# A change to a kernel

A Trainium2 kernel in raw Bass. Each change is traced through the code before it is run; then its result is given, and at the end why.

## The inputs

From the reference program:

~~~python
kernel_name = 'mk_dlrm_tower_d1_rec_r8_3a6445'
~~~

The reference program's inputs, by name, type and shape:

~~~text
dense_ctx: float32 [512, 16]
ids: int32 [512, 39]
tbl_0: float32 [1250, 16]
tbl_1: float32 [1250, 16]
tbl_2: float32 [12500, 16]
tbl_3: float32 [1250, 16]
tbl_4: float32 [125000, 16]
tbl_5: float32 [1250, 16]
tbl_6: float32 [1250, 16]
tbl_7: float32 [12500, 16]
tbl_8: float32 [125000, 16]
tbl_9: float32 [1250, 16]
tbl_10: float32 [125000, 16]
tbl_11: float32 [1000, 16]
tbl_12: float32 [1000, 16]
tbl_13: float32 [125000, 16]
tbl_14: float32 [1000, 16]
tbl_15: float32 [125000, 16]
tbl_16: float32 [1250, 16]
tbl_17: float32 [1250, 16]
tbl_18: float32 [1250, 16]
tbl_19: float32 [125000, 16]
tbl_20: float32 [1250, 16]
tbl_21: float32 [1250, 16]
tbl_22: float32 [12500, 16]
tbl_23: float32 [12500, 16]
tbl_24: float32 [12500, 16]
tbl_25: float32 [12500, 16]
tbl_26: float32 [125000, 16]
tbl_27: float32 [125000, 16]
tbl_28: float32 [1000, 16]
tbl_29: float32 [1000, 16]
tbl_30: float32 [1250, 16]
tbl_31: float32 [125000, 16]
tbl_32: float32 [125000, 16]
tbl_33: float32 [12500, 16]
tbl_34: float32 [1250, 16]
tbl_35: float32 [125000, 16]
tbl_36: float32 [1000, 16]
tbl_37: float32 [12500, 16]
tbl_38: float32 [1250, 16]
W_top1: float32 [272, 512]
b_top1: float32 [512]
W_top2: float32 [512, 256]
b_top2: float32 [256]
W_top3: float32 [256, 1]
L0_rec_W1: float32 [128, 39, 39]
L0_rec_b1: float32 [128]
L0_rec_W2: float32 [128, 128, 39]
L0_rec_b2: float32 [128]
~~~

## The kernel

This version passes the check below.

~~~python
import concourse.bass as bass
from concourse import mybir
from contextlib import ExitStack
TABLES = 39
def build_tower(nc, dense_t, ids, tables, w1_fwd, w1_rev, b1, w2_t, b2, w_top1, b_top1, w_top2,
                b_top2, w_top3, y_out):
    F32, F32R, I32 = mybir.dt.float32, mybir.dt.float32r, mybir.dt.int32
    ALU = mybir.AluOpType
    ACT = mybir.ActivationFunctionType
    AX = mybir.AxisListType.X
    P = 128
    BATCH, FIELDS = ids.shape
    D = tables[0].shape[1]
    S = b1.shape[0]
    BLOCKS = BATCH // P
    TILES = 4
    STEPS_PER_BLOCK = D // TILES
    STEPS = BLOCKS * STEPS_PER_BLOCK
    LEAD = 2
    SHIFTS = (FIELDS + 1) // 2
    PAIRS = FIELDS * SHIFTS
    KS = P // FIELDS
    KR = KS * FIELDS
    KT = -(-SHIFTS // KS)
    k_rows = [min(KR, PAIRS - KR * t) for t in range(KT)]
    WIDE = FIELDS + SHIFTS - 1
    STEP_X0 = FIELDS * TILES
    NS = TILES * P
    PAIR = 2
    GM = 4
    KINDS = "AVAVAAVAAV"
    NG = len(KINDS)
    groups = [(g, min(GM, FIELDS - GM * g)) for g in range(NG)]
    V_GROUPS = [x for x in groups if KINDS[x[0]] == "V"]
    A_GROUPS = [x for x in groups if KINDS[x[0]] == "A"]
    NV, NA = len(V_GROUPS), len(A_GROUPS)
    V_OPS = sum(n for _, n in V_GROUPS)
    ADDS = NA - 2
    V_RING, A_RING = 2, 4
    assert (TILES * NV) % V_RING == 0 and (TILES * NA) % A_RING == 0
    assert KINDS[-1] == "V" and GM * NG >= FIELDS and all(n == GM for _, n in A_GROUPS)
    T_AT = 20
    STAGE_AT = T_AT - 3
    X0T_AT = T_AT + 2
    L1_AT = [11, 14, 18, 21, 25, 28, 32]
    PAIRS_AT = [at - 4 for at in L1_AT]
    RELU_AT = L1_AT[-1] + 1
    LO_AT = RELU_AT + 2
    P1_AT = 3
    FAR0_BY = "VAVVAAA"
    FINISH_AT = [(2, 1), (2, 2), (2, 3), (3, 0), (3, 1)]
    HID1, HID2 = w_top1.shape[1], w_top2.shape[1]
    C1, C2 = HID1 // P, HID2 // P
    DENSE = dense_t.shape[0]
    ctx = ExitStack()
    with ctx:
        def sb(name, shape, dt=F32):
            return ctx.enter_context(nc.sbuf_tensor(name, shape, dt))
        def pb(name, shape):
            return ctx.enter_context(nc.psum_tensor(name, shape, F32))
        def sem(name):
            return ctx.enter_context(nc.semaphore(name))
        ids_sb = sb("ids_sb", [P, BLOCKS * FIELDS], I32)
        ids_blk = sb("ids_blk", [P, FIELDS], I32)
        rows = sb("rows", [P, WIDE * D])
        x0 = sb("x0", [P, STEPS * STEP_X0])
        factors0 = sb("factors0", [P, KT + 1, TILES * KR])
        x0_step = sb("x0_step", [P, STEP_X0])
        x0_t = sb("x0_t", [PAIR * FIELDS, TILES // PAIR, P])
        scratch = nc.dram_tensor("x0_scratch", (WIDE, NS), F32, kind="Internal").ap()
        near = sb("near", [KR, NS])
        far = sb("far", [KR, KT, NS])
        pairs = sb("pairs", [KR, KT, NS])
        ident = sb("ident", [P, P])
        ones = sb("ones", [P, P])
        w1f = sb("w1f", [KR, KT, S])
        w1r = sb("w1r", [KR, KT, S])
        w1s = sb("w1s", [KR, KT, S])
        w2 = sb("w2", [S, FIELDS * S])
        w2_hi = sb("w2_hi", [S, FIELDS * S], F32R)
        w2_lo = sb("w2_lo", [S, FIELDS * S], F32R)
        b1c = sb("b1c", [S, 1])
        b2r = sb("b2r", [P, S])
        x1 = sb("x1", [S, NS])
        x1_hi = sb("x1_hi", [S, NS], F32R)
        x1_lo = sb("x1_lo", [S, NS], F32R)
        prod = sb("prod", [P, NA, GM * S])
        psum_g = sb("psum_g", [P, 2, GM * S])
        acc = sb("acc", [P, 2, 2 * S])
        fold = sb("fold", [P, GM * S])
        total = sb("total", [P, S])
        p1 = sb("p1", [S, STEPS * P])
        p2 = sb("p2", [P, STEPS * S])
        p1_t = sb("p1_t", [S, BATCH])
        p2_n = sb("p2_n", [P, BLOCKS, S])
        p2_t = sb("p2_t", [S, BATCH])
        dense = sb("dense", [DENSE, BATCH])
        wt1 = sb("wt1", [P, 2, HID1])
        wt1_dense = sb("wt1_dense", [DENSE, HID1])
        wt2 = sb("wt2", [P, C1, HID2])
        wt3 = sb("wt3", [P, C2])
        bt1 = sb("bt1", [P, C1])
        bt2 = sb("bt2", [P, C2])
        hid1 = sb("hid1", [P, C1, BATCH])
        hid2 = sb("hid2", [P, C2, BATCH])
        y_sb = sb("y_sb", [1, BATCH])
        yv = [pb(f"yv{i}", [P, GM * S]) for i in range(V_RING)]
        ya = [pb(f"ya{i}", [P, GM * S]) for i in range(A_RING)]
        x0_ps = pb("x0_ps", [PAIR * FIELDS, TILES // PAIR * P])
        x1_ps = pb("x1_ps", [P, NS])
        far0_banks = yv + ya
        ids_in = sem("ids_in")
        w1_in = sem("w1_in")
        w2_in = sem("w2_in")
        bias_in = sem("bias_in")
        mlp_in = sem("mlp_in")
        ones_set = sem("ones_set")
        ident_set = sem("ident_set")
        ids_staged = sem("ids_staged")
        rows_in = sem("rows_in")
        x0_ready = sem("x0_ready")
        w1_fold = sem("w1_fold")
        w2_hi_set = sem("w2_hi_set")
        w2_lo_set = sem("w2_lo_set")
        wrap_set = sem("wrap_set")
        near0_laid = sem("near0_laid")
        far0_laid_a = sem("far0_laid_a")
        far0_laid_v = sem("far0_laid_v")
        near0_full = sem("near0_full")
        near0_set = sem("near0_set")
        far0_full = sem("far0_full")
        x0_staged = sem("x0_staged")
        x0t_full = sem("x0t_full")
        x0t_set = sem("x0t_set")
        scratch_in = sem("scratch_in")
        factors_in = sem("factors_in")
        pairs_done = sem("pairs_done")
        l1_done = sem("l1_done")
        x1_done = sem("x1_done")
        hi_done = sem("hi_done")
        lo_done = sem("lo_done")
        p1_done = sem("p1_done")
        ya_full = sem("ya_full")
        yv_full = sem("yv_full")
        prod_done = sem("prod_done")
        added = sem("added")
        macs = sem("macs")
        fold_a = sem("fold_a")
        fold_b = sem("fold_b")
        fold_c = sem("fold_c")
        fold_d = sem("fold_d")
        p2_done = sem("p2_done")
        p_sums = sem("p_sums")
        p2t_full = sem("p2t_full")
        p2t_set = sem("p2t_set")
        h1_full = sem("h1_full")
        h1_set = sem("h1_set")
        h2_full = sem("h2_full")
        h2_set = sem("h2_set")
        y_full = sem("y_full")
        y_set = sem("y_set")
        y_stored = sem("y_stored")
        def factor0_rows(shift, n):
            return bass.AP(rows, (shift or 0) * D, [[WIDE * D, P], [1, TILES], [0 if shift is None else D, n],
                                                    [D, FIELDS]])
        def factor0_slot(slot, n):
            return factors0[:, slot, :].rearrange("p (q j m) -> p q j m", q=TILES, j=KS)[:, :, 0:n, :]
        def x0_scalar(i, q, m):
            return x0[:, bass.ds(i * STEP_X0 + (m * TILES + q), 1)]
        def w2_cols(w, g, n):
            return w[:, GM * g * S:(GM * g + n) * S]
        block = ctx.enter_context(nc.Block())
        @block.sync
        def _(sp):
            sp.dma_start(ids_sb[:].rearrange("p (k f) -> p k f", f=FIELDS),
                         ids.rearrange("(k p) f -> p k f", p=P)).then_inc(ids_in, 16)
            full = KR * (KT - 1)
            for dst, src in ((w1f, w1_fwd), (w1r, w1_rev)):
                sp.dma_start(dst[:, 0:KT - 1, :],
                             src[0:full, :].rearrange("(t p) s -> p t s", p=KR)).then_inc(w1_in, 16)
                sp.dma_start(dst[0:k_rows[-1], KT - 1, :], src[full:PAIRS, :]).then_inc(w1_in, 16)
            sp.dma_start(b1c[:], b1.rearrange("(s a) -> s a", a=1)).then_inc(bias_in, 16)
            sp.dma_start(b2r[:], b2.partition_broadcast(P)).then_inc(bias_in, 16)
            sp.dma_start(w2[:], w2_t).then_inc(w2_in, 16)
            sp.dma_start(dense[:], dense_t).then_inc(mlp_in, 16)
            sp.dma_start(wt1[:], w_top1[0:2 * P, :].rearrange("(k p) n -> p k n", p=P)).then_inc(mlp_in, 16)
            sp.dma_start(wt1_dense[:], w_top1[2 * P:2 * P + DENSE, :]).then_inc(mlp_in, 16)
            sp.dma_start(wt2[:], w_top2.rearrange("(k p) n -> p k n", p=P)).then_inc(mlp_in, 16)
            sp.dma_start(wt3[:], w_top3).then_inc(mlp_in, 16)
            sp.dma_start(bt1[:], b_top1).then_inc(mlp_in, 16)
            sp.dma_start(bt2[:], b_top2).then_inc(mlp_in, 16)
            def spread_factors(i):
                sp.wait_ge(x0t_set, i)
                for r in range(PAIR):
                    to = scratch.rearrange("f (j r b) -> f j r b", r=PAIR, b=P)[:, :, r, :]
                    of = x0_t[r * FIELDS:(r + 1) * FIELDS]
                    sp.dma_start(to[0:FIELDS], of).then_inc(scratch_in, 16)
                    sp.dma_start(to[FIELDS:WIDE], of[0:WIDE - FIELDS]).then_inc(scratch_in, 16)
                sp.wait_ge(scratch_in, i * (32 * PAIR))
                sp.wait_ge(l1_done, i)
                for j in range(KS):
                    part = slice(j * FIELDS, (j + 1) * FIELDS)
                    n = len(range(j, SHIFTS, KS))
                    src = bass.AP(scratch.tensor, j * NS, [[NS, FIELDS], [KS * NS, n], [1, NS]])
                    sp.dma_start(near[part, :], scratch[0:FIELDS, :]).then_inc(factors_in, 16)
                    sp.dma_start(far[part, 0:n, :], src).then_inc(factors_in, 16)
            with nc.sync.Fori(1, STEPS) as i:
                spread_factors(i)
            sp.wait_ge(y_set, 1)
            sp.dma_start(y_out.rearrange("b a -> a b"), y_sb[:]).then_inc(y_stored, 16)
            sp.wait_ge(y_stored, 16)
        @block.gpsimd
        def _(pool):
            def stage_ids(blk):
                nc.gpsimd.tensor_copy(ids_blk[:], ids_sb[:, bass.ds(blk * FIELDS, FIELDS)]).then_inc(ids_staged, 1)
                pool.wait_ge(ids_staged, blk + 1)
            def gather(fields):
                for f in fields:
                    nc.gpsimd.indirect_dma_start(
                        out=rows[:, f * D:(f + 1) * D], out_offset=None, in_=tables[f],
                        in_offset=bass.IndirectOffsetOnAxis(ap=ids_blk[:, f:f + 1], axis=0)).then_inc(rows_in, 16)
            def spread_x0(blk):
                pool.wait_ge(rows_in, (blk + 1) * (16 * FIELDS))
                n = STEPS_PER_BLOCK * STEP_X0
                nc.gpsimd.tensor_copy(
                    x0[:, bass.ds(blk * n, n)].rearrange("p (k f t) -> p k f t", k=STEPS_PER_BLOCK, t=TILES),
                    rows[:, 0:FIELDS * D].rearrange("p (f k t) -> p k f t", k=STEPS_PER_BLOCK, t=TILES)
                ).then_inc(x0_ready, STEPS_PER_BLOCK)
            def add_tile(i, q, fields=()):
                tile = i * TILES + q
                out = psum_g[:, q % 2, :]
                for j in range(ADDS):
                    pool.wait_ge(prod_done, tile * NA + (j + 2))
                    if j == 0:
                        if not (isinstance(i, int) and i == 0 and q < 2):
                            pool.wait_ge(fold_a, tile - 1)
                        before = prod[:, 0, :]
                    else:
                        pool.wait_ge(added, tile * ADDS + j)
                        before = out
                    nc.gpsimd.tensor_tensor(out, before, prod[:, j + 1, :], ALU.add).then_inc(added, 1)
                    gather(fields[j::ADDS])
            def steps_and_block(steps, blk, fields):
                tiles, n = len(steps) * TILES, len(fields)
                for k, i in enumerate(steps):
                    for q in range(TILES):
                        at = k * TILES + q
                        add_tile(i, q, fields[at * n // tiles:(at + 1) * n // tiles])
                spread_x0(blk)
            pool.wait_ge(ids_in, 16)
            stage_ids(0)
            gather(range(FIELDS))
            nc.gpsimd.memset(ones[:], 1.0).then_inc(ones_set, 1)
            pool.wait_ge(ones_set, 1)
            nc.gpsimd.affine_select(out=ident[:], in_=ones[:], compare_op=ALU.is_equal, fill=0.0, base=0,
                                    pattern=[[-1, P]], channel_multiplier=1).then_inc(ident_set, 1)
            spread_x0(0)
            pool.wait_ge(x0_ready, STEPS_PER_BLOCK)
            pool.wait_ge(x0_staged, 1)
            pool.wait_ge(near0_laid, 1)
            pool.wait_ge(far0_laid_a, FAR0_BY.count("A"))
            pool.wait_ge(far0_laid_v, FAR0_BY.count("V"))
            stage_ids(1)
            gather(range(FIELDS // 2))
            steps_and_block(range(STEPS_PER_BLOCK - LEAD), 1, range(FIELDS // 2, FIELDS))
            with nc.gpsimd.Fori(2, BLOCKS) as blk:
                pool.wait_ge(x0_ready, blk * STEPS_PER_BLOCK)
                stage_ids(blk)
                first = blk * STEPS_PER_BLOCK - (STEPS_PER_BLOCK + LEAD)
                steps_and_block([first + k for k in range(STEPS_PER_BLOCK)], blk, range(FIELDS))
            with nc.gpsimd.Fori(STEPS - STEPS_PER_BLOCK - LEAD, STEPS) as i:
                for q in range(TILES):
                    add_tile(i, q)
        @block.tensor
        def _(pe):
            def transpose_factor0(bank, slot, n):
                for q in range(TILES):
                    last = nc.tensor.transpose(bank[0:n, q * P:(q + 1) * P],
                                               factors0[:, slot, q * KR:q * KR + n], ident[:])
                return last
            def transpose_x0(i):
                pe.wait_ge(x0_staged, i)
                if not (isinstance(i, int) and i == 1):
                    pe.wait_ge(x0t_set, i - 1)
                n = PAIR * FIELDS
                for j in range(TILES // PAIR):
                    last = nc.tensor.transpose(x0_ps[0:n, j * P:(j + 1) * P], x0_step[:, j * n:(j + 1) * n], ident[:])
                last.then_inc(x0t_full, 1)
            def layer1(i, t):
                pe.wait_ge(pairs_done, i * KT + (t + 1))
                if t == 0 and not (isinstance(i, int) and i == 0):
                    pe.wait_ge(x1_done, i)
                n = k_rows[t]
                last = nc.tensor.matmul(x1_ps[:], w1s[0:n, t, :], pairs[0:n, t, :],
                                        start=(t == 0), stop=(t == KT - 1))
                if t == KT - 1:
                    last.then_inc(l1_done, 1)
            def layer2(i, q, g, n):
                tile = i * TILES + q
                static = isinstance(i, int)
                if KINDS[g] == "V":
                    k = V_GROUPS.index((g, n))
                    if not (static and tile * NV + k < V_RING):
                        back = k - V_RING
                        done = sum(m for _, m in V_GROUPS[:back % NV + 1]) + (back // NV) * V_OPS
                        pe.wait_ge(macs, tile * V_OPS + done)
                    bank, full = yv[(q * NV + k) % V_RING], yv_full
                else:
                    k = A_GROUPS.index((g, n))
                    if not (static and tile * NA + k < A_RING):
                        pe.wait_ge(prod_done, tile * NA + (k - A_RING + 1))
                    bank, full = ya[(q * NA + k) % A_RING], ya_full
                out = bank[:, 0:n * S]
                hi, lo = x1_hi[:, q * P:(q + 1) * P], x1_lo[:, q * P:(q + 1) * P]
                nc.tensor.matmul(out, hi, w2_cols(w2_hi, g, n), start=True, stop=False)
                nc.tensor.matmul(out, hi, w2_cols(w2_lo, g, n), start=False, stop=False)
                nc.tensor.matmul(out, lo, w2_cols(w2_hi, g, n), start=False, stop=True).then_inc(full, 1)
            def step(i, ahead):
                for q in range(TILES):
                    if q == 0:
                        pe.wait_ge(lo_done, i * 2 + 1)
                    if q == TILES - 1:
                        pe.wait_ge(lo_done, i * 2 + 2)
                    for g, n in groups:
                        layer2(i, q, g, n)
                        at = q * NG + g
                        if ahead > 1 and at == T_AT:
                            transpose_x0(i + 2)
                        if ahead > 0 and at in L1_AT:
                            layer1(i + 1, L1_AT.index(at))
            pe.wait_ge(ident_set, 1)
            pe.wait_ge(near0_laid, 1)
            transpose_factor0(x1_ps, KT, KR).then_inc(near0_full, 1)
            pe.wait_ge(w1_fold, 2)
            for t in range(KT):
                if FAR0_BY[t] == "V":
                    pe.wait_ge(far0_laid_v, FAR0_BY[:t + 1].count("V"))
                else:
                    pe.wait_ge(far0_laid_a, FAR0_BY[:t + 1].count("A"))
                if t >= len(far0_banks):
                    pe.wait_ge(pairs_done, t - len(far0_banks) + 1)
                transpose_factor0(far0_banks[t % len(far0_banks)], t, k_rows[t]).then_inc(far0_full, 1)
                if t == 2:
                    transpose_x0(1)
                if t == 3:
                    pe.wait_ge(near0_set, 1)
                if t >= 3:
                    layer1(0, t - 3)
            for t in range(KT - 3, KT):
                layer1(0, t)
            pe.wait_ge(w2_hi_set, 1)
            pe.wait_ge(w2_lo_set, 1)
            step(0, 2)
            with nc.tensor.Fori(1, STEPS - 2) as i:
                step(i, 2)
            step(STEPS - 2, 1)
            step(STEPS - 1, 0)
            pe.wait_ge(mlp_in, 16 * 7)
            pe.wait_ge(p_sums, 2)
            for k in range(BLOCKS):
                last = nc.tensor.transpose(x1_ps[:, k * P:(k + 1) * P], p2_n[:, k, :], ident[:])
            last.then_inc(p2t_full, 1)
            for c in range(C1):
                cols = slice(c * P, (c + 1) * P)
                nc.tensor.matmul(ya[c][:], wt1[:, 0, cols], p1_t[:], start=True, stop=False)
                nc.tensor.matmul(ya[c][:], wt1_dense[:, cols], dense[:], start=False, stop=False)
                pe.wait_ge(p2t_set, 1)
                nc.tensor.matmul(ya[c][:], wt1[:, 1, cols], p2_t[:], start=False, stop=True).then_inc(h1_full, 1)
            for k in range(C1):
                pe.wait_ge(h1_set, k + 1)
                for c in range(C2):
                    last = nc.tensor.matmul(yv[c][:], wt2[:, k, c * P:(c + 1) * P], hid1[:, k, :],
                                            start=(k == 0), stop=(k == C1 - 1))
                    if k == C1 - 1:
                        last.then_inc(h2_full, 1)
            for k in range(C2):
                pe.wait_ge(h2_set, k + 1)
                last = nc.tensor.matmul(x1_ps[0:1, :], wt3[:, k:k + 1], hid2[:, k, :],
                                        start=(k == 0), stop=(k == C2 - 1))
            last.then_inc(y_full, 1)
        @block.scalar
        def _(act):
            def stage_x0(i):
                if isinstance(i, int) and i == 1:
                    act.wait_ge(rows_in, 16 * FIELDS)
                    of = rows[:, 0:FIELDS * D].rearrange("p (f d) -> p f d", d=D)[:, :, TILES:2 * TILES]
                else:
                    act.wait_ge(x0_ready, i + 1)
                    act.wait_ge(x0t_full, i - 1)
                    of = x0[:, bass.ds(i * STEP_X0, STEP_X0)].rearrange("p (f t) -> p f t", t=TILES)
                nc.scalar.copy(x0_step[:].rearrange("p (t f) -> p f t", t=TILES), of).then_inc(x0_staged, 1)
            def copy_x0t(i):
                act.wait_ge(x0t_full, i)
                if not (isinstance(i, int) and i == 1):
                    act.wait_ge(scratch_in, (i - 1) * (32 * PAIR))
                    act.wait_ge(factors_in, (i - 1) * (32 * KS))
                nc.scalar.copy(x0_t[:].rearrange("p j b -> p (j b)"), x0_ps[:]).then_inc(x0t_set, 1)
            def relu_x1(i):
                act.wait_ge(l1_done, i + 1)
                if not (isinstance(i, int) and i == 0):
                    act.wait_ge(lo_done, i * 2)
                    act.wait_ge(p1_done, i)
                nc.scalar.activation(x1[:], x1_ps[:], ACT.Relu, bias=b1c[:, 0:1]).then_inc(x1_done, 1)
            def split_hi(i, part):
                cols = slice(0, NS - P) if part == 0 else slice(NS - P, NS)
                act.wait_ge(x1_done, i + 1)
                if not (isinstance(i, int) and i == 0):
                    act.wait_ge(yv_full, i * (TILES * NV) - (NV if part == 0 else 0))
                nc.scalar.copy(x1_hi[:, cols], x1[:, cols]).then_inc(hi_done, 1)
            def products(i, q, k):
                g, n = A_GROUPS[k]
                tile = i * TILES + q
                act.wait_ge(ya_full, tile * NA + (k + 1))
                if not (isinstance(i, int) and tile == 0):
                    if k <= ADDS:
                        act.wait_ge(added, (tile - 1) * ADDS + max(k, 1))
                    else:
                        act.wait_ge(fold_a, tile)
                bank = ya[(q * NA + k) % A_RING]
                for j in range(n):
                    last = nc.scalar.activation(prod[:, k, j * S:(j + 1) * S], bank[:, j * S:(j + 1) * S],
                                                ACT.Copy, scale=x0_scalar(i, q, GM * g + j))
                last.then_inc(prod_done, 1)
            def step(i, ahead):
                for q in range(TILES):
                    for g, n in groups:
                        if KINDS[g] == "A":
                            products(i, q, A_GROUPS.index((g, n)))
                        at = q * NG + g
                        if ahead > 1 and at == STAGE_AT:
                            stage_x0(i + 2)
                        if ahead > 1 and at == X0T_AT:
                            copy_x0t(i + 2)
                        if ahead > 0 and at == RELU_AT:
                            relu_x1(i + 1)
                            split_hi(i + 1, 0)
                if ahead > 0:
                    split_hi(i + 1, 1)
            act.wait_ge(w2_in, 16)
            nc.scalar.copy(w2_hi[:], w2[:]).then_inc(w2_hi_set, 1)
            act.wait_ge(rows_in, 16 * FIELDS)
            nc.scalar.copy(factor0_slot(KT, KS), factor0_rows(None, KS)).then_inc(near0_laid, 1)
            act.wait_ge(wrap_set, 1)
            for t in range(KT):
                if FAR0_BY[t] == "A":
                    n = k_rows[t] // FIELDS
                    nc.scalar.copy(factor0_slot(t, n), factor0_rows(KS * t, n)).then_inc(far0_laid_a, 1)
                if t == 1:
                    act.wait_ge(near0_full, 1)
                    nc.scalar.copy(near[:], x1_ps[0:KR, :]).then_inc(near0_set, 1)
                    stage_x0(1)
                if t == KT - 2:
                    copy_x0t(1)
            act.wait_ge(bias_in, 32)
            relu_x1(0)
            split_hi(0, 0)
            split_hi(0, 1)
            act.wait_ge(x0_ready, 1)
            step(0, 2)
            with nc.scalar.Fori(1, STEPS - 2) as i:
                step(i, 2)
            step(STEPS - 2, 1)
            step(STEPS - 1, 0)
            act.wait_ge(p2t_full, 1)
            nc.scalar.copy(p2_t[:], x1_ps[:]).then_inc(p2t_set, 1)
            act.wait_ge(mlp_in, 16 * 7)
            for c in range(C1):
                act.wait_ge(h1_full, c + 1)
                nc.scalar.activation(hid1[:, c, :], ya[c][:], ACT.Relu, bias=bt1[:, c:c + 1]).then_inc(h1_set, 1)
            for c in range(C2):
                act.wait_ge(h2_full, c + 1)
                nc.scalar.activation(hid2[:, c, :], yv[c][:], ACT.Relu, bias=bt2[:, c:c + 1]).then_inc(h2_set, 1)
            act.wait_ge(y_full, 1)
            nc.scalar.copy(y_sb[:], x1_ps[0:1, :]).then_inc(y_set, 1)
        @block.vector
        def _(dve):
            def multiply_pairs(i, t):
                n = k_rows[t]
                if isinstance(i, int) and i == 0:
                    if t == 0:
                        dve.wait_ge(near0_set, 1)
                    dve.wait_ge(far0_full, t + 1)
                    far_t = far0_banks[t % len(far0_banks)][0:n, :]
                else:
                    if t == 0:
                        dve.wait_ge(factors_in, i * (32 * KS))
                        dve.wait_ge(l1_done, i)
                    far_t = far[0:n, t, :]
                nc.vector.tensor_tensor(pairs[0:n, t, :], near[0:n, :], far_t, ALU.mult).then_inc(pairs_done, 1)
            def split_lo(i, part):
                cols = slice(0, NS - P) if part == 0 else slice(NS - P, NS)
                dve.wait_ge(hi_done, i * 2 + (part + 1))
                nc.vector.tensor_tensor(x1_lo[:, cols], x1[:, cols], x1_hi[:, cols], ALU.subtract).then_inc(lo_done, 1)
            def sum_x1(i):
                dve.wait_ge(x1_done, i + 1)
                nc.vector.tensor_reduce(p1[:, bass.ds(i * P, P)], x1[:].rearrange("s (q b) -> s b q", b=P),
                                        AX, ALU.add).then_inc(p1_done, 1)
            def mac_group(i, q, k, first):
                g, n = V_GROUPS[k]
                tile = i * TILES + q
                dve.wait_ge(yv_full, tile * NV + (k + 1))
                bank = yv[(q * NV + k) % V_RING]
                for j in range(n):
                    op = sum(m for _, m in V_GROUPS[:k]) + j
                    half = acc[:, q % 2, (op % 2) * S:(op % 2 + 1) * S]
                    y = bank[:, j * S:(j + 1) * S]
                    x = x0_scalar(i, q, GM * g + j)
                    if op == 0:
                        nc.vector.scalar_tensor_tensor(out=half, in0=y, scalar=x, in1=b2r[:], op0=ALU.mult,
                                                       op1=ALU.add).then_inc(macs, 1)
                    elif op == 1:
                        nc.vector.tensor_scalar(half, y, x, None, ALU.mult).then_inc(macs, 1)
                    else:
                        dve.wait_ge(macs, tile * V_OPS + (op - 1))
                        nc.vector.scalar_tensor_tensor(out=half, in0=y, scalar=x, in1=half, op0=ALU.mult,
                                                       op1=ALU.add).then_inc(macs, 1)
                    if (k, j) in FINISH_AT and not (first and q == 0):
                        part = FINISH_AT.index((k, j))
                        if q > 0:
                            finish_tile(i, q - 1, part)
                        else:
                            finish_tile(i - 1, TILES - 1, part)
            def finish_tile(i, q, part):
                tile = i * TILES + q
                begun = isinstance(i, int) and tile == 0
                if part == 0:
                    dve.wait_ge(added, (tile + 1) * ADDS)
                    dve.wait_ge(prod_done, (tile + 1) * NA)
                    if not begun:
                        dve.wait_ge(fold_d, tile)
                    nc.vector.tensor_tensor(fold[:], psum_g[:, q % 2, :], prod[:, NA - 1, :], ALU.add).then_inc(fold_a, 1)
                if part == 1:
                    dve.wait_ge(fold_a, tile + 1)
                    nc.vector.tensor_tensor(fold[:, 0:2 * S], fold[:, 0:2 * S], fold[:, 2 * S:4 * S], ALU.add).then_inc(fold_b, 1)
                if part == 2:
                    dve.wait_ge(fold_b, tile + 1)
                    dve.wait_ge(macs, (tile + 1) * V_OPS)
                    nc.vector.tensor_tensor(fold[:, 0:2 * S], fold[:, 0:2 * S], acc[:, q % 2, :], ALU.add).then_inc(fold_c, 1)
                if part == 3:
                    dve.wait_ge(fold_c, tile + 1)
                    if not begun:
                        dve.wait_ge(p2_done, tile)
                    nc.vector.tensor_tensor(total[:], fold[:, 0:S], fold[:, S:2 * S], ALU.add).then_inc(fold_d, 1)
                if part == 4:
                    dve.wait_ge(fold_d, tile + 1)
                    out = p2[:, bass.ds(i * S, S)]
                    if q == 0:
                        nc.vector.tensor_scalar(out, total[:], 0.0, None, ALU.max).then_inc(p2_done, 1)
                    else:
                        dve.wait_ge(p2_done, tile)
                        nc.vector.scalar_tensor_tensor(out=out, in0=total[:], scalar=0.0, in1=out, op0=ALU.max,
                                                       op1=ALU.add).then_inc(p2_done, 1)
            def step(i, first, ahead):
                for q in range(TILES):
                    for g, n in groups:
                        if KINDS[g] == "V":
                            mac_group(i, q, V_GROUPS.index((g, n)), first)
                        at = q * NG + g
                        if at == P1_AT:
                            sum_x1(i)
                        if ahead > 0 and at in PAIRS_AT:
                            multiply_pairs(i + 1, PAIRS_AT.index(at))
                        if ahead > 0 and at == LO_AT:
                            split_lo(i + 1, 0)
                if ahead > 0:
                    split_lo(i + 1, 1)
            dve.wait_ge(w1_in, 16 * 4)
            nc.vector.tensor_tensor(w1s[:, 0:KT - 1, :], w1f[:, 0:KT - 1, :], w1r[:, 0:KT - 1, :],
                                    ALU.add).then_inc(w1_fold, 1)
            dve.wait_ge(w1_fold, 1)
            nc.vector.tensor_copy(w1s[0:FIELDS, 0, :], w1f[0:FIELDS, 0, :])
            nc.vector.tensor_tensor(w1s[0:k_rows[-1], KT - 1, :], w1f[0:k_rows[-1], KT - 1, :],
                                    w1r[0:k_rows[-1], KT - 1, :], ALU.add).then_inc(w1_fold, 1)
            dve.wait_ge(w2_hi_set, 1)
            nc.vector.tensor_tensor(w2_lo[:], w2[:], w2_hi[:], ALU.subtract).then_inc(w2_lo_set, 1)
            dve.wait_ge(bias_in, 32)
            dve.wait_ge(rows_in, 16 * FIELDS)
            nc.vector.tensor_copy(rows[:, FIELDS * D:WIDE * D],
                                  rows[:, 0:(WIDE - FIELDS) * D]).then_inc(wrap_set, 1)
            dve.wait_ge(wrap_set, 1)
            for t in range(KT):
                if FAR0_BY[t] == "V":
                    n = k_rows[t] // FIELDS
                    nc.vector.tensor_copy(factor0_slot(t, n), factor0_rows(KS * t, n)).then_inc(far0_laid_v, 1)
            for t in range(KT):
                multiply_pairs(0, t)
            split_lo(0, 0)
            split_lo(0, 1)
            dve.wait_ge(x0_ready, 1)
            step(0, True, 1)
            with nc.vector.Fori(1, STEPS - 1) as i:
                step(i, False, 1)
            step(STEPS - 1, False, 0)
            for part in range(len(FINISH_AT)):
                finish_tile(STEPS - 1, TILES - 1, part)
            dve.wait_ge(p1_done, STEPS)
            nc.vector.tensor_reduce(p1_t[:].rearrange("s (k b) -> s k b", b=P),
                                    p1[:].rearrange("s (k j b) -> s k b j", k=BLOCKS, b=P),
                                    AX, ALU.add).then_inc(p_sums, 1)
            dve.wait_ge(p2_done, STEPS * TILES)
            nc.vector.tensor_reduce(p2_n[:], p2[:].rearrange("p (k j s) -> p k s j", k=BLOCKS, s=S),
                                    AX, ALU.add).then_inc(p_sums, 1)
def kernel(**inputs):
    import numpy as np
    import concourse.bacc as bacc
    from concourse import mybir as mb
    from concourse.bass_utils import run_bass_kernel_spmd
    fields = TABLES
    shifts = (fields + 1) // 2
    m = np.tile(np.arange(fields), shifts)
    far = (m + np.repeat(np.arange(shifts), fields)) % fields
    w1 = np.asarray(inputs["L0_rec_W1"])
    def columns(a):
        return np.asarray(a).reshape(-1, 128).T
    arrays = {
        "dense_t": np.asarray(inputs["dense_ctx"]).T,
        "ids": inputs["ids"],
        **{f"tbl_{f}": inputs[f"tbl_{f}"] for f in range(fields)},
        "w1_fwd": w1[:, m, far].T,
        "w1_rev": w1[:, far, m].T,
        "b1": inputs["L0_rec_b1"],
        "w2_t": np.asarray(inputs["L0_rec_W2"]).transpose(1, 2, 0).reshape(128, -1),
        "b2": inputs["L0_rec_b2"],
        "w_top1": inputs["W_top1"], "b_top1": columns(inputs["b_top1"]),
        "w_top2": inputs["W_top2"], "b_top2": columns(inputs["b_top2"]),
        "w_top3": columns(inputs["W_top3"]),
    }
    arrays = {k: np.ascontiguousarray(a) for k, a in arrays.items()}
    batch = arrays["ids"].shape[0]
    nc = bacc.Bacc("TRN2", target_bir_lowering=False, num_devices=1)
    aps = {k: nc.dram_tensor(k, a.shape, mb.dt.from_np(a.dtype), kind="ExternalInput").ap() for k, a in arrays.items()}
    tables = [aps.pop(f"tbl_{f}") for f in range(fields)]
    y_out = nc.dram_tensor("y_out", (batch, 1), mb.dt.float32, kind="ExternalOutput").ap()
    build_tower(nc, tables=tables, y_out=y_out, **aps)
    result = run_bass_kernel_spmd(nc, [arrays], core_ids=[0])
    return result.results[0]["y_out"]
~~~

## The check

Each version is built for the chip and then run in the instruction-level simulator with its race detector on. The run must end, and the outputs must be finite and agree with the reference within bounds. A version can fail by a data race, a semaphore race, a deadlock, NaN or inf, wrong values, a read of memory that it has not written, or a refusal by the build. The simulator fills memory that was never written with NaN and refuses most reads of bytes that still belong to an earlier tile. The race detector takes semaphore waits and drains, with what follows from them, as order. Queue order serves between TensorE's matmuls and transposes, except in the row-tile case below; on another engine it does not order a compute instruction's write after an earlier compute instruction's read, whatever the distance. It also counts as data races, when nothing orders them, two engines on one PSUM bank and 32-partition quadrant, reads included; two matmuls from different row tiles of one tiling mode into one bank and quadrant; and two Pool instructions in which different Q7 cores both read or both write the same 16 partitions, the cores being counted from each operand's start partition. A wait on an engine's compute instruction covers its earlier compute instructions. Most reads of SBUF or PSUM bytes last written under another tensor's name are refused, padding included.

## Change 1, to the kernel above

~~~diff
--- before.py
+++ after.py
@@ -49,9 +49,17 @@
     P1_AT = 3
     FAR0_BY = "VAVVAAA"
     FINISH_AT = [(2, 1), (2, 2), (2, 3), (3, 0), (3, 1)]
+    MLP_AT = [6, 9, 12, 15, 18, 22, 26, 30]
+    RELUS_AT = [at + 2 for at in MLP_AT]
+    LAST_MLP_AT = 34
+    P1_SUM_AT, P2_SUM_AT = 5, 2
     HID1, HID2 = w_top1.shape[1], w_top2.shape[1]
     C1, C2 = HID1 // P, HID2 // P
     DENSE = dense_t.shape[0]
+    assert len(MLP_AT) == 1 + C1 + C2 + 1
+    LAST = slice((BLOCKS - 1) * P, BLOCKS * P)
+    FRONT = slice(0, (BLOCKS - 1) * P)
+    NF = (BLOCKS - 1) * P
     ctx = ExitStack()
     with ctx:
         def sb(name, shape, dt=F32):
@@ -92,7 +100,7 @@
         p1 = sb("p1", [S, STEPS * P])
         p2 = sb("p2", [P, STEPS * S])
         p1_t = sb("p1_t", [S, BATCH])
-        p2_n = sb("p2_n", [P, BLOCKS, S])
+        p2_n = sb("p2_n", [P, BLOCKS - 1, S])
         p2_t = sb("p2_t", [S, BATCH])
         dense = sb("dense", [DENSE, BATCH])
         wt1 = sb("wt1", [P, 2, HID1])
@@ -106,7 +114,7 @@
         y_sb = sb("y_sb", [1, BATCH])
         yv = [pb(f"yv{i}", [P, GM * S]) for i in range(V_RING)]
         ya = [pb(f"ya{i}", [P, GM * S]) for i in range(A_RING)]
-        x0_ps = pb("x0_ps", [PAIR * FIELDS, TILES // PAIR * P])
+        x0_ps = pb("x0_ps", [P, NS])
         x1_ps = pb("x1_ps", [P, NS])
         far0_banks = yv + ya
         ids_in = sem("ids_in")
@@ -150,13 +158,18 @@
         fold_c = sem("fold_c")
         fold_d = sem("fold_d")
         p2_done = sem("p2_done")
-        p_sums = sem("p_sums")
+        p1_summed = sem("p1_summed")
+        p2_summed = sem("p2_summed")
         p2t_full = sem("p2t_full")
         p2t_set = sem("p2t_set")
         h1_full = sem("h1_full")
         h1_set = sem("h1_set")
+        h1_last_a = sem("h1_last_a")
+        h1_last_v = sem("h1_last_v")
         h2_full = sem("h2_full")
         h2_set = sem("h2_set")
+        h2_last_a = sem("h2_last_a")
+        h2_last_v = sem("h2_last_v")
         y_full = sem("y_full")
         y_set = sem("y_set")
         y_stored = sem("y_stored")
@@ -206,7 +219,7 @@
                     sp.dma_start(far[part, 0:n, :], src).then_inc(factors_in, 16)
             with nc.sync.Fori(1, STEPS) as i:
                 spread_factors(i)
-            sp.wait_ge(y_set, 1)
+            sp.wait_ge(y_set, 2)
             sp.dma_start(y_out.rearrange("b a -> a b"), y_sb[:]).then_inc(y_stored, 16)
             sp.wait_ge(y_stored, 16)
         @block.gpsimd
@@ -315,6 +328,79 @@
                 nc.tensor.matmul(out, hi, w2_cols(w2_hi, g, n), start=True, stop=False)
                 nc.tensor.matmul(out, hi, w2_cols(w2_lo, g, n), start=False, stop=False)
                 nc.tensor.matmul(out, lo, w2_cols(w2_hi, g, n), start=False, stop=True).then_inc(full, 1)
+            def hidden1(out, c, rows_of, start, stop):
+                for k, (w, x) in enumerate(rows_of):
+                    last = nc.tensor.matmul(out, w[:, c * P:(c + 1) * P], x, start=start and k == 0,
+                                            stop=stop and k == len(rows_of) - 1)
+                return last
+            def front_mlp(u):
+                if u == 0:
+                    pe.wait_ge(p2_summed, 1)
+                    pe.wait_ge(x1_done, STEPS)
+                    for k in range(BLOCKS - 1):
+                        last = nc.tensor.transpose(x1_ps[:, k * P:(k + 1) * P], p2_n[:, k, :], ident[:])
+                    last.then_inc(p2t_full, 1)
+                elif u <= C1:
+                    c = u - 1
+                    if c == 0:
+                        pe.wait_ge(mlp_in, 16 * 7)
+                        pe.wait_ge(p1_summed, 1)
+                        pe.wait_ge(p2t_set, 1)
+                        pe.wait_ge(x0t_set, STEPS - 1)
+                    if c >= 2:
+                        pe.wait_ge(h1_set, c - 1)
+                    hidden1((x0_ps, x1_ps)[c % 2][:, 0:NF], c,
+                            ((wt1[:, 0, :], p1_t[:, FRONT]), (wt1_dense, dense[:, FRONT]),
+                             (wt1[:, 1, :], p2_t[:, FRONT])), True, True).then_inc(h1_full, 1)
+                elif u <= C1 + C2:
+                    c = u - 1 - C1
+                    if c == 0:
+                        pe.wait_ge(h1_set, C1)
+                    for k in range(C1):
+                        last = nc.tensor.matmul((x0_ps, x1_ps)[c % 2][:, 0:NF], wt2[:, k, c * P:(c + 1) * P],
+                                                hid1[:, k, FRONT], start=(k == 0), stop=(k == C1 - 1))
+                    last.then_inc(h2_full, 1)
+                else:
+                    pe.wait_ge(h2_set, C2)
+                    for k in range(C2):
+                        last = nc.tensor.matmul(x0_ps[0:1, 0:NF], wt3[:, k:k + 1], hid2[:, k, FRONT],
+                                                start=(k == 0), stop=(k == C2 - 1))
+                    last.then_inc(y_full, 1)
+            def last_mlp_begun():
+                for c in range(C1):
+                    hidden1(x1_ps[:, c * P:(c + 1) * P], c,
+                            ((wt1[:, 0, :], p1_t[:, LAST]), (wt1_dense, dense[:, LAST])), c == 0, False)
+                pe.wait_ge(y_set, 1)
+                pe.wait_ge(p2_done, (STEPS - 1) * TILES)
+                for i in range(STEPS - STEPS_PER_BLOCK, STEPS - 1):
+                    nc.tensor.matmul(x0_ps[:, 0:P], p2[:, i * S:(i + 1) * S], ident[:],
+                                     start=(i == STEPS - STEPS_PER_BLOCK), stop=False)
+            def last_mlp():
+                pe.wait_ge(p2_done, STEPS * TILES)
+                nc.tensor.matmul(x0_ps[:, 0:P], p2[:, (STEPS - 1) * S:STEPS * S], ident[:], start=False,
+                                 stop=True).then_inc(p2t_full, 1)
+                pe.wait_ge(p2t_set, 2)
+                for c in range(C1):
+                    hidden1(x1_ps[:, c * P:(c + 1) * P], c, ((wt1[:, 1, :], p2_t[:, LAST]),), False,
+                            True).then_inc(h1_full, 1)
+                for k in range(C1):
+                    if k % 2 == 0:
+                        pe.wait_ge(h1_last_a, k // 2 + 1)
+                    else:
+                        pe.wait_ge(h1_last_v, k // 2 + 1)
+                    for c in range(C2):
+                        last = nc.tensor.matmul(ya[c][:, 0:P], wt2[:, k, c * P:(c + 1) * P], hid1[:, k, LAST],
+                                                start=(k == 0), stop=(k == C1 - 1))
+                        if k == C1 - 1:
+                            last.then_inc(h2_full, 1)
+                for k in range(C2):
+                    if k % 2 == 0:
+                        pe.wait_ge(h2_last_a, k // 2 + 1)
+                    else:
+                        pe.wait_ge(h2_last_v, k // 2 + 1)
+                    last = nc.tensor.matmul(yv[0][0:1, 0:P], wt3[:, k:k + 1], hid2[:, k, LAST],
+                                            start=(k == 0), stop=(k == C2 - 1))
+                last.then_inc(y_full, 1)
             def step(i, ahead):
                 for q in range(TILES):
                     if q == 0:
@@ -328,6 +414,10 @@
                             transpose_x0(i + 2)
                         if ahead > 0 and at in L1_AT:
                             layer1(i + 1, L1_AT.index(at))
+                        if ahead == 0 and at in MLP_AT:
+                            front_mlp(MLP_AT.index(at))
+                        if ahead == 0 and at == LAST_MLP_AT:
+                            last_mlp_begun()
             pe.wait_ge(ident_set, 1)
             pe.wait_ge(near0_laid, 1)
             transpose_factor0(x1_ps, KT, KR).then_inc(near0_full, 1)
@@ -355,29 +445,7 @@
                 step(i, 2)
             step(STEPS - 2, 1)
             step(STEPS - 1, 0)
-            pe.wait_ge(mlp_in, 16 * 7)
-            pe.wait_ge(p_sums, 2)
-            for k in range(BLOCKS):
-                last = nc.tensor.transpose(x1_ps[:, k * P:(k + 1) * P], p2_n[:, k, :], ident[:])
-            last.then_inc(p2t_full, 1)
-            for c in range(C1):
-                cols = slice(c * P, (c + 1) * P)
-                nc.tensor.matmul(ya[c][:], wt1[:, 0, cols], p1_t[:], start=True, stop=False)
-                nc.tensor.matmul(ya[c][:], wt1_dense[:, cols], dense[:], start=False, stop=False)
-                pe.wait_ge(p2t_set, 1)
-                nc.tensor.matmul(ya[c][:], wt1[:, 1, cols], p2_t[:], start=False, stop=True).then_inc(h1_full, 1)
-            for k in range(C1):
-                pe.wait_ge(h1_set, k + 1)
-                for c in range(C2):
-                    last = nc.tensor.matmul(yv[c][:], wt2[:, k, c * P:(c + 1) * P], hid1[:, k, :],
-                                            start=(k == 0), stop=(k == C1 - 1))
-                    if k == C1 - 1:
-                        last.then_inc(h2_full, 1)
-            for k in range(C2):
-                pe.wait_ge(h2_set, k + 1)
-                last = nc.tensor.matmul(x1_ps[0:1, :], wt3[:, k:k + 1], hid2[:, k, :],
-                                        start=(k == 0), stop=(k == C2 - 1))
-            last.then_inc(y_full, 1)
+            last_mlp()
         @block.scalar
         def _(act):
             def stage_x0(i):
@@ -394,7 +462,8 @@
                 if not (isinstance(i, int) and i == 1):
                     act.wait_ge(scratch_in, (i - 1) * (32 * PAIR))
                     act.wait_ge(factors_in, (i - 1) * (32 * KS))
-                nc.scalar.copy(x0_t[:].rearrange("p j b -> p (j b)"), x0_ps[:]).then_inc(x0t_set, 1)
+                nc.scalar.copy(x0_t[:].rearrange("p j b -> p (j b)"),
+                               x0_ps[0:PAIR * FIELDS, 0:TILES // PAIR * P]).then_inc(x0t_set, 1)
             def relu_x1(i):
                 act.wait_ge(l1_done, i + 1)
                 if not (isinstance(i, int) and i == 0):
@@ -421,6 +490,37 @@
                     last = nc.scalar.activation(prod[:, k, j * S:(j + 1) * S], bank[:, j * S:(j + 1) * S],
                                                 ACT.Copy, scale=x0_scalar(i, q, GM * g + j))
                 last.then_inc(prod_done, 1)
+            def front_mlp(u):
+                bank = (x0_ps, x1_ps)[(u - 1) % 2]
+                if u == 0:
+                    act.wait_ge(p2t_full, 1)
+                    nc.scalar.copy(p2_t[:, FRONT], x1_ps[:, 0:NF]).then_inc(p2t_set, 1)
+                elif u <= C1:
+                    c = u - 1
+                    act.wait_ge(h1_full, c + 1)
+                    nc.scalar.activation(hid1[:, c, FRONT], bank[:, 0:NF], ACT.Relu,
+                                         bias=bt1[:, c:c + 1]).then_inc(h1_set, 1)
+                elif u <= C1 + C2:
+                    c = u - 1 - C1
+                    act.wait_ge(h2_full, c + 1)
+                    nc.scalar.activation(hid2[:, c, FRONT], bank[:, 0:NF], ACT.Relu,
+                                         bias=bt2[:, c:c + 1]).then_inc(h2_set, 1)
+                else:
+                    act.wait_ge(y_full, 1)
+                    nc.scalar.copy(y_sb[:, FRONT], x0_ps[0:1, 0:NF]).then_inc(y_set, 1)
+            def last_mlp():
+                act.wait_ge(p2t_full, 2)
+                nc.scalar.copy(p2_t[:, LAST], x0_ps[:, 0:P]).then_inc(p2t_set, 1)
+                for c in range(0, C1, 2):
+                    act.wait_ge(h1_full, C1 + c + 1)
+                    nc.scalar.activation(hid1[:, c, LAST], x1_ps[:, c * P:(c + 1) * P], ACT.Relu,
+                                         bias=bt1[:, c:c + 1]).then_inc(h1_last_a, 1)
+                for c in range(0, C2, 2):
+                    act.wait_ge(h2_full, C2 + c + 1)
+                    nc.scalar.activation(hid2[:, c, LAST], ya[c][:, 0:P], ACT.Relu,
+                                         bias=bt2[:, c:c + 1]).then_inc(h2_last_a, 1)
+                act.wait_ge(y_full, 2)
+                nc.scalar.copy(y_sb[:, LAST], yv[0][0:1, 0:P]).then_inc(y_set, 1)
             def step(i, ahead):
                 for q in range(TILES):
                     for g, n in groups:
@@ -434,6 +534,8 @@
                         if ahead > 0 and at == RELU_AT:
                             relu_x1(i + 1)
                             split_hi(i + 1, 0)
+                        if ahead == 0 and at in RELUS_AT:
+                            front_mlp(RELUS_AT.index(at))
                 if ahead > 0:
                     split_hi(i + 1, 1)
             act.wait_ge(w2_in, 16)
@@ -461,17 +563,7 @@
                 step(i, 2)
             step(STEPS - 2, 1)
             step(STEPS - 1, 0)
-            act.wait_ge(p2t_full, 1)
-            nc.scalar.copy(p2_t[:], x1_ps[:]).then_inc(p2t_set, 1)
-            act.wait_ge(mlp_in, 16 * 7)
-            for c in range(C1):
-                act.wait_ge(h1_full, c + 1)
-                nc.scalar.activation(hid1[:, c, :], ya[c][:], ACT.Relu, bias=bt1[:, c:c + 1]).then_inc(h1_set, 1)
-            for c in range(C2):
-                act.wait_ge(h2_full, c + 1)
-                nc.scalar.activation(hid2[:, c, :], yv[c][:], ACT.Relu, bias=bt2[:, c:c + 1]).then_inc(h2_set, 1)
-            act.wait_ge(y_full, 1)
-            nc.scalar.copy(y_sb[:], x1_ps[0:1, :]).then_inc(y_set, 1)
+            last_mlp()
         @block.vector
         def _(dve):
             def multiply_pairs(i, t):
@@ -550,6 +642,15 @@
                         dve.wait_ge(p2_done, tile)
                         nc.vector.scalar_tensor_tensor(out=out, in0=total[:], scalar=0.0, in1=out, op0=ALU.max,
                                                        op1=ALU.add).then_inc(p2_done, 1)
+            def last_mlp():
+                for c in range(1, C1, 2):
+                    dve.wait_ge(h1_full, C1 + c + 1)
+                    nc.vector.tensor_scalar(hid1[:, c, LAST], x1_ps[:, c * P:(c + 1) * P], bt1[:, c:c + 1], 0.0,
+                                            ALU.add, ALU.max).then_inc(h1_last_v, 1)
+                for c in range(1, C2, 2):
+                    dve.wait_ge(h2_full, C2 + c + 1)
+                    nc.vector.tensor_scalar(hid2[:, c, LAST], ya[c][:, 0:P], bt2[:, c:c + 1], 0.0,
+                                            ALU.add, ALU.max).then_inc(h2_last_v, 1)
             def step(i, first, ahead):
                 for q in range(TILES):
                     for g, n in groups:
@@ -562,6 +663,17 @@
                             multiply_pairs(i + 1, PAIRS_AT.index(at))
                         if ahead > 0 and at == LO_AT:
                             split_lo(i + 1, 0)
+                        if ahead == 0 and at == P1_SUM_AT:
+                            dve.wait_ge(p1_done, STEPS)
+                            nc.vector.tensor_reduce(p1_t[:].rearrange("s (k b) -> s k b", b=P),
+                                                    p1[:].rearrange("s (k j b) -> s k b j", k=BLOCKS, b=P),
+                                                    AX, ALU.add).then_inc(p1_summed, 1)
+                        if ahead == 0 and at == P2_SUM_AT:
+                            front = slice(0, (BLOCKS - 1) * STEPS_PER_BLOCK * S)
+                            dve.wait_ge(p2_done, (BLOCKS - 1) * STEPS_PER_BLOCK * TILES)
+                            nc.vector.tensor_reduce(p2_n[:], p2[:, front].rearrange("p (k j s) -> p k s j",
+                                                                                    k=BLOCKS - 1, s=S),
+                                                    AX, ALU.add).then_inc(p2_summed, 1)
                 if ahead > 0:
                     split_lo(i + 1, 1)
             dve.wait_ge(w1_in, 16 * 4)
@@ -593,13 +705,7 @@
             step(STEPS - 1, False, 0)
             for part in range(len(FINISH_AT)):
                 finish_tile(STEPS - 1, TILES - 1, part)
-            dve.wait_ge(p1_done, STEPS)
-            nc.vector.tensor_reduce(p1_t[:].rearrange("s (k b) -> s k b", b=P),
-                                    p1[:].rearrange("s (k j b) -> s k b j", k=BLOCKS, b=P),
-                                    AX, ALU.add).then_inc(p_sums, 1)
-            dve.wait_ge(p2_done, STEPS * TILES)
-            nc.vector.tensor_reduce(p2_n[:], p2[:].rearrange("p (k j s) -> p k s j", k=BLOCKS, s=S),
-                                    AX, ALU.add).then_inc(p_sums, 1)
+            last_mlp()
 def kernel(**inputs):
     import numpy as np
     import concourse.bacc as bacc
~~~

### Trace

1. Hunks, in order.
 - Constants: `MLP_AT`, `RELUS_AT`, `LAST_MLP_AT`, `P1_SUM_AT`, `P2_SUM_AT`, the slices `LAST`/`FRONT`, and `NF`.
 - `p2_n` shrinks to `BLOCKS - 1` slabs. `x0_ps` grows from [78, 256] to [P, NS].
 - Semaphores: `p_sums` is replaced by `p1_summed` and `p2_summed`. `h1_last_a/v` and `h2_last_a/v` are added.
 - Sync: waits `y_set` 2.
 - TensorE: `front_mlp`, `last_mlp_begun` and `last_mlp` on `x0_ps`, `x1_ps`, `ya`, `yv[0]`. The old tail goes.
 - ScalarE: `copy_x0t` reads a slice, `front_mlp` and `last_mlp` are added, and the old tail with its `mlp_in` wait goes.
 - VectorE: `last_mlp` is added, and both sums move inside the last step.

2. Sizes. The old `ya[c][:]` (512 columns) took `p1_t[:]`, so BATCH = 512 and BLOCKS = 4. S = 128 from the host reshape. The old tail used `ya[c]` for c < C1 (at most 4) and `yv[c]` for c < C2 (at most 2), and the new assert gives C1 + C2 = 6, so C1 = 4 and C2 = 2. FRONT is 0:384, LAST is 384:512, NF = 384. PSUM: 2 + 4 + 1 + 1 tensors, each 512 fp32 = 2 KiB, gives 16 KiB, exactly the eight banks. SBUF does not grow. The build closes on space.

3. VectorE sums. At at = 2 of the last step the wait is `p2_done` 12·STEPS_PER_BLOCK. Tiles finished by then number 4(STEPS-1) - 1 = 16·SPB - 5, enough for SPB of 2 or more. The read covers columns of the first three blocks, which later `finish_tile` calls do not write. At at = 5 the wait is `p1_done` STEPS. `sum_x1(STEPS-1)` was issued at at = 3, so it is met. Does PE stall before feeding it? PE blocks on `p2_summed` only at at = 6, after group 1 is issued, and VectorE needs only that group for at = 2. Closed.

4. Front, u = 0. PE waits `x1_done` STEPS, so the last relu read of `x1_ps` is over, then transposes three slabs. ScalarE at at = 8 first does products of group 8, which needs `fold_a` of the previous tile. VectorE makes it at group 6, fed by PE before its at = 6 stop. Then ScalarE copies `x1_ps[:, 0:NF]` and raises `p2t_set` to 1. PE needs that at at = 9. No cycle.

5. Front, u = 1 to 4. c = 0 goes to `x0_ps` after `x0t_set` STEPS-1 (copies run for i = 1..STEPS-1, total STEPS-1). c = 1 goes to `x1_ps`, whose last reader is covered by `p2t_set`. c = 2 waits `h1_set` 1 and c = 3 waits 2, each covering the earlier read of its bank. ScalarE's `bank = (x0_ps, x1_ps)[(u - 1) % 2]` matches, since u - 1 = c. Each group starts with `start=True` and stops at its third matmul.

6. Front, u = 5 to 7. u = 5 waits `h1_set` 4 and writes `x0_ps`. u = 6 writes `x1_ps`, free by the same wait. ScalarE picks indices 4 % 2 = 0 and 5 % 2 = 1, which match. u = 7 waits `h2_set` 2 and writes row 0 of `x0_ps`. ScalarE's turns at 24, 28, 32 each follow the PE turns at 22, 26, 30 and precede the next one. The removed ScalarE `mlp_in` wait: `bt1` is read after `h1_full` 1, and PE raised that only after `mlp_in` 112, so the order carries over.

7. `last_mlp_begun`, at = 34. Four column ranges of `x1_ps` are opened with `start` only for c = 0, k = 0. Does c = 1 add to stale data? The Trainium skill's PSUM page says the first flagged matmul clears the written-bits of the whole 2 KiB bank over the quadrants written, so unflagged first writes to disjoint columns overwrite. Correct values. `x1_ps`'s last reader (u = 6) is covered by `h2_set` 2. `x0_ps` waits `y_set` 1, raised by ScalarE at at = 32. `p2_done` (STEPS-1)·4 is met during tile q = 0, when the previous step's last tile finishes. `p2` times `ident` gives the transpose, summed over the block's steps.

8. `last_mlp`, first part. PE waits `p2_done` STEPS·4, adds the last slab and raises `p2t_full` to 2. ScalarE copies 128 columns and raises `p2t_set` to 2. PE then runs, with no wait between trips:
 `for c in range(C1): hidden1(x1_ps[:, c * P:(c + 1) * P], c, ..., False, True).then_inc(h1_full, 1)`.
 `h1_full` stood at 4 from the front, so c = 0 raises 5, c = 1 raises 6, c = 2 raises 7, c = 3 raises 8.

9. Readers. ScalarE: `act.wait_ge(h1_full, C1 + c + 1)`, that is 5 for c = 0, then it reads `x1_ps[:, 0:128]`. PE's c = 1 matmul writes `x1_ps[:, 128:256]`. Does anything order the two? ScalarE's wait of 5 covers only c = 0. PE's next wait after the loop is `h1_last_a` 1, which comes after all four matmuls. Nothing orders the read against c = 1, 2 and 3. All four ranges lie in one 512-column fp32 tensor, one 2 KiB bank, over all 128 partitions, so the quadrants coincide too. The PSUM page counts disjoint columns of one bank and quadrant as a collision between a TensorE write and an engine read.

10. Second pair in the same place. VectorE: `dve.wait_ge(h1_full, C1 + c + 1)`, that is 6 for c = 1, then `tensor_scalar` reads `x1_ps[:, 128:256]`. PE's c = 2 and c = 3 writes are unordered with it, and so is ScalarE's read of columns 0:128 or 256:384. The check counts reads against reads on one bank and quadrant. `h1_last_a` and `h1_last_v` are waited on only by PE, so neither reader waits for the other. This is unordered on any schedule.

11. The rest. Hidden layer two writes `ya[0]` and `ya[1]`, separate banks, one reader each. ScalarE's older reads of `ya` precede its `h1_last_a` increment, so PE's wait covers them. `h2_full` goes 2 to 3 and 4, matching `C2 + c + 1`. `yv[0]` is written after `h1_last_v`, which covers VectorE's reads. `y_full` reaches 2 and `y_set` 2, and Sync waits 2. `tensor_scalar` takes one PSUM tensor, an SBUF pointer scalar and an immediate, which is legal. No semaphore has two incrementing engines, and every wait is reachable, so the run would end.

12. Weighing. Waits, counts, written-bits and arithmetic hold. The fault is in the last block's first hidden layer, where four outputs share the bank `x1_ps`. There ScalarE and VectorE start reading on per-output counts while PE still writes the bank and while each other reads. It holds on every schedule, because it is missing order rather than timing. The forecast is a data race by PSUM bank conflict.

Verdict before the run: it fails with a data race (chance of passing: 3 in 100).

### Result

The version failed with a data race.

~~~text
PsumBankConflict: PSUM bank conflict (core 0): Activation READ(x1_ps) and the earlier PE WRITE(x1_ps) both use PSUM bank 7, partitions 0-31, and nothing orders them: the earlier instruction is PE instruction #2133 and engine Activation is only synchronized with PE instructions through #2132.
Prior Instruction I-2184 :  PE Matmult out=[dt.float32@x1_ps_set+128:[[512, 128], [1, 128]]] in=[dt.float32@p2_t_set+384:[[512, 128], [1, 128]], dt.float32@wt1_set+640:[[1024, 128], [1, 128]]] start_tensor_calc=False stop_tensor_calc=True tile_size=(128, 128) tile_position=(0, 0)  update:S[h1_full]++1
Current Instruction I-3572 : ACT Activation wait:S[h1_full]>=5 out=[dt.float32@hid1_set+384:[[2048, 128], [1, 128]]] in=[dt.float32@x1_ps_set:[[512, 128], [1, 128]], dt.float32@bt1_set:[[4, 128], [1, 1]], 1, 0] func=ActivationFunctionType.Relu  update:S[h1_last_a]++1
~~~

## Trying a fix

Step 9 found this fault and step 10 its twin. PE #2133 is the c = 1 matmul, writing x1_ps columns 128:256; Activation, waiting h1_full>=5, is synchronized only through #2132, c = 0. One cure is to give each reader its own bank and a wait for that bank's last write.

~~~diff
--- before.py
+++ after.py
@@ -368,12 +368,12 @@
                     last.then_inc(y_full, 1)
             def last_mlp_begun():
+                pe.wait_ge(y_set, 1)
                 for c in range(C1):
-                    hidden1(x1_ps[:, c * P:(c + 1) * P], c,
-                            ((wt1[:, 0, :], p1_t[:, LAST]), (wt1_dense, dense[:, LAST])), c == 0, False)
-                pe.wait_ge(y_set, 1)
+                    hidden1((x1_ps, x0_ps)[c % 2][:, c * P:(c + 1) * P], c,
+                            ((wt1[:, 0, :], p1_t[:, LAST]), (wt1_dense, dense[:, LAST])), c < 2, False)
                 pe.wait_ge(p2_done, (STEPS - 1) * TILES)
                 for i in range(STEPS - STEPS_PER_BLOCK, STEPS - 1):
                     nc.tensor.matmul(x0_ps[:, 0:P], p2[:, i * S:(i + 1) * S], ident[:],
-                                     start=(i == STEPS - STEPS_PER_BLOCK), stop=False)
+                                     start=False, stop=False)
             def last_mlp():
                 pe.wait_ge(p2_done, STEPS * TILES)
@@ -382,5 +382,5 @@
                 pe.wait_ge(p2t_set, 2)
                 for c in range(C1):
-                    hidden1(x1_ps[:, c * P:(c + 1) * P], c, ((wt1[:, 1, :], p2_t[:, LAST]),), False,
+                    hidden1((x1_ps, x0_ps)[c % 2][:, c * P:(c + 1) * P], c, ((wt1[:, 1, :], p2_t[:, LAST]),), False,
                             True).then_inc(h1_full, 1)
                 for k in range(C1):
@@ -513,5 +513,5 @@
                 nc.scalar.copy(p2_t[:, LAST], x0_ps[:, 0:P]).then_inc(p2t_set, 1)
                 for c in range(0, C1, 2):
-                    act.wait_ge(h1_full, C1 + c + 1)
+                    act.wait_ge(h1_full, 2 * C1 - 1)
                     nc.scalar.activation(hid1[:, c, LAST], x1_ps[:, c * P:(c + 1) * P], ACT.Relu,
                                          bias=bt1[:, c:c + 1]).then_inc(h1_last_a, 1)
@@ -645,6 +645,6 @@
             def last_mlp():
                 for c in range(1, C1, 2):
-                    dve.wait_ge(h1_full, C1 + c + 1)
-                    nc.vector.tensor_scalar(hid1[:, c, LAST], x1_ps[:, c * P:(c + 1) * P], bt1[:, c:c + 1], 0.0,
+                    dve.wait_ge(h1_full, 2 * C1)
+                    nc.vector.tensor_scalar(hid1[:, c, LAST], x0_ps[:, c * P:(c + 1) * P], bt1[:, c:c + 1], 0.0,
                                             ALU.add, ALU.max).then_inc(h1_last_v, 1)
                 for c in range(1, C2, 2):
~~~

Even outputs stay in x1_ps, read by ScalarE after h1_full 7; odd ones use x0_ps columns 128:256 and 384:512, read by VectorE after 8. The p2 sum keeps columns 0:128, and its copy precedes the final odd writes through p2t_set 2. No space is added. The risk is the written-bits: x0_ps is cleared once, by c = 1, so the unflagged p2 sum must overwrite first. A hidden second fault is the other risk. Chance of passing: 88 in 100.

The patched version stopped with an error in the simulator.

~~~text
RuntimeError: I-2184: start=False matmul into x0_ps outside an open accumulation group in that PSUM bank (none started, already stopped, or the data belongs to another group): missing start=True?
~~~

### A second try, on top of the first

The first fault did not show again before this stop, but the patch fell short: it put the p2 sum and the odd outputs into one accumulation group of x0_ps. The last p2 matmul has stop=True, and only then does c = 1 in last_mlp write x0_ps with start=False. I-2184 is likely that write, outside an open group in its bank. The same slip stands in x1_ps: c = 0 stops before c = 2. One repair is one group per bank, stopped by its last matmul and read afterwards. So x0_ps gets its own p2 group back. The odd outputs go to ya[3], begun before the last p2 wait, once prod_done STEPS * TILES * NA covers ScalarE's last read there; layer two uses only ya[0] and ya[1]. Only c = 2 and c = 3 now stop.

~~~diff
--- before.py
+++ after.py
@@ -369,12 +369,16 @@
             def last_mlp_begun():
                 pe.wait_ge(y_set, 1)
-                for c in range(C1):
-                    hidden1((x1_ps, x0_ps)[c % 2][:, c * P:(c + 1) * P], c,
-                            ((wt1[:, 0, :], p1_t[:, LAST]), (wt1_dense, dense[:, LAST])), c < 2, False)
+                for c in range(0, C1, 2):
+                    hidden1(x1_ps[:, c * P:(c + 1) * P], c,
+                            ((wt1[:, 0, :], p1_t[:, LAST]), (wt1_dense, dense[:, LAST])), c == 0, False)
                 pe.wait_ge(p2_done, (STEPS - 1) * TILES)
                 for i in range(STEPS - STEPS_PER_BLOCK, STEPS - 1):
                     nc.tensor.matmul(x0_ps[:, 0:P], p2[:, i * S:(i + 1) * S], ident[:],
-                                     start=False, stop=False)
+                                     start=(i == STEPS - STEPS_PER_BLOCK), stop=False)
             def last_mlp():
+                pe.wait_ge(prod_done, STEPS * TILES * NA)
+                for c in range(1, C1, 2):
+                    hidden1(ya[3][:, c * P:(c + 1) * P], c,
+                            ((wt1[:, 0, :], p1_t[:, LAST]), (wt1_dense, dense[:, LAST])), c == 1, False)
                 pe.wait_ge(p2_done, STEPS * TILES)
                 nc.tensor.matmul(x0_ps[:, 0:P], p2[:, (STEPS - 1) * S:STEPS * S], ident[:], start=False,
@@ -382,6 +386,6 @@
                 pe.wait_ge(p2t_set, 2)
                 for c in range(C1):
-                    hidden1((x1_ps, x0_ps)[c % 2][:, c * P:(c + 1) * P], c, ((wt1[:, 1, :], p2_t[:, LAST]),), False,
-                            True).then_inc(h1_full, 1)
+                    hidden1((x1_ps, ya[3])[c % 2][:, c * P:(c + 1) * P], c, ((wt1[:, 1, :], p2_t[:, LAST]),), False,
+                            c >= C1 - 2).then_inc(h1_full, 1)
                 for k in range(C1):
                     if k % 2 == 0:
@@ -646,5 +650,5 @@
                 for c in range(1, C1, 2):
                     dve.wait_ge(h1_full, 2 * C1)
-                    nc.vector.tensor_scalar(hid1[:, c, LAST], x0_ps[:, c * P:(c + 1) * P], bt1[:, c:c + 1], 0.0,
+                    nc.vector.tensor_scalar(hid1[:, c, LAST], ya[3][:, c * P:(c + 1) * P], bt1[:, c:c + 1], 0.0,
                                             ALU.add, ALU.max).then_inc(h1_last_v, 1)
                 for c in range(1, C2, 2):
~~~

Each bank holds one group that starts once and stops at its last matmul. ScalarE reads x1_ps after h1_full 7 and VectorE reads ya[3] after 8, so neither meets a write or the other reader. The added prod_done wait needs only products whose groups PE has already issued, so it closes no cycle. What remains is how the simulator treats c = 2 and c = 3 joining an open group at other columns; the earlier run passed such first writes in x1_ps. Chance of passing: 88 in 100.

The patched version passed the check.

The pass confirms that the patch cures the bank conflict; it was not run on a chip. "The same slip stands in x1_ps" is not proven: the first message lists a `start_tensor_calc=False` write there after c = 0's stop, and that refusal did not appear. The patch gives up release per output and the odd outputs' start inside the last step. The `y_set` wait could return below the even outputs' loop.

## Why change 1 failed

Accesses by two engines are kept apart per bank and quadrant, not per address: so say the check's text and the Trainium skill's PSUM page. Before the change each first-layer output had a bank of its own, `ya[c]`, and ScalarE alone read it.

The second stop was of another kind: as the message puts it, the unflagged matmul there was outside an open accumulation group in its bank, and the first patch let the p2 sum's `stop=True` come before the odd outputs' last matmuls. On trn2 the PSUM page measures no effect from the stop flag, so that stop concerns the simulator's bookkeeping of groups.

A chip would be exposed to the conflict: the page measures a TensorE write against a ScalarE read at disjoint columns of one bank raising `PSUM_COLLISION`, with wrong data for colliding readers. Whether the two overlap in time on a chip is not run.

The trace in hindsight. The forecast was right. Step 9 decided it, naming the reported pair, and step 8's count holds against the message.

Step 10's further pairs, VectorE's read against PE's c = 2 and c = 3 writes and against ScalarE's reads, were not reported separately. They follow from the same lines, and the patched version removes them: ScalarE alone reads the outputs in `x1_ps`, VectorE alone those in `ya[3]`, each after that bank's last write. Step 7's written-bits argument is supported for the even outputs, where c = 2 still joins c = 0's group unflagged. The pass also supports the front schedule of steps 3 to 6, whose lines the patches leave unchanged.

To carry over. When several matmul outputs are packed into column ranges of one PSUM bank and readers are released by a per-output count, check each reader against the later writes to that bank and against readers on other engines, by bank and quadrant rather than by column. When outputs move to another bank, check also which accumulation group is open there and where it stops.
